# A change to a kernel

A Trainium2 kernel in Tile. Each change is traced through the code before it is run; then its result is given, and at the end why.

## The inputs

From the reference program:

~~~python
kernel_name = 'mk_recurrent_d1_jaxref_r2_96d178'
~~~

The reference program's inputs, by name, type and shape:

~~~text
L0_attn_x: float32 [8, 1024, 512]
L0_attn_local_qkv_w: float32 [512, 384]
L0_attn_sparse_qkv_w: float32 [512, 384]
L0_attn_memory_bank: float32 [64, 128]
L0_attn_memory_proj_w: float32 [512, 128]
L0_attn_mem_out_w: float32 [256, 128]
L0_attn_mem_out_b: float32 [128]
L0_attn_pred_in_w: float32 [512, 128]
L0_attn_pred_in_b: float32 [128]
L0_attn_pred1_w: float32 [128, 256]
L0_attn_pred1_b: float32 [256]
L0_attn_pred2_w: float32 [256, 128]
L0_attn_pred2_b: float32 [128]
L0_attn_warboss_w: float32 [512, 512]
L0_attn_warboss_b: float32 [512]
L0_ffn_w1: float32 [512, 2048]
L0_ffn_b1: float32 [2048]
L0_ffn_w2: float32 [2048, 512]
L0_ffn_b2: float32 [512]
~~~

## The kernel

This version passes the check below. Lines that stand in the diff are not repeated here, as marked.

~~~python
from contextlib import ExitStack
import concourse.bass as bass
import concourse.tile as tile
from concourse import mybir
from concourse.bass import ts
from concourse.masks import make_identity
from concourse._compat import with_exitstack
F32 = mybir.dt.float32
AF = mybir.ActivationFunctionType
ALU = mybir.AluOpType
AX = mybir.AxisListType
PSUM = bass.MemoryType.PSUM
P = 128
LOWEST = -3.4028234663852886e38
@with_exitstack
def kernel_body(
    ctx: ExitStack,
    tc: tile.TileContext,
    x: bass.AP,
    local_qkv_w: bass.AP,
    sparse_qkv_w: bass.AP,
    memory_bank: bass.AP,
    memory_proj_w: bass.AP,
    mem_out_w: bass.AP,
    mem_out_b: bass.AP,
    pred_in_w: bass.AP,
    pred_in_b: bass.AP,
    pred1_w: bass.AP,
    pred1_b: bass.AP,
    pred2_w: bass.AP,
    pred2_b: bass.AP,
    warboss_w: bass.AP,
    warboss_b: bass.AP,
    ffn_w1: bass.AP,
    ffn_b1: bass.AP,
    ffn_w2: bass.AP,
    ffn_b2: bass.AP,
    out: bass.AP,
):
    nc = tc.nc
    B, S, D = x.shape
    HD = local_qkv_w.shape[1] // 3
    M = memory_bank.shape[0]
    W = ffn_w1.shape[1]
    assert HD == P and D % P == 0 and S % 512 == 0
    NT = S // P
    NP = NT // 2
    NG = NT // 4
    T = 2 * P
    ND = D // P
    NW = W // P
    WC = 2
    NWC = NW // WC
    KTOP = max(1, int(S * 0.1))
    ROUNDS = (KTOP + 7) // 8
    SCALE = HD ** (-0.5)
    EPS = 1e-05
    LOCAL, SPARSE = 0, 1
# ... lines 59 to 67 stand in the diff
            self.engine = engine
        def __getattr__(self, name):
            made = getattr(self.engine, name)
            def issue(*args, **kwargs):
                r = made(*args, **kwargs)
                before = last.get(self.engine)
                if before is not None:
                    tc.add_manual_dep(
                        r.ins,
                        before,
                        mybir.DependencyInfo(
                            mybir.DependencyClass.NoSync, mybir.DependencyReason.DATA
                        ),
                        reason="in_order",
                    )
                last[self.engine] = r.ins.name
                return r
            return issue
# ... lines 86 to 93 stand in the diff
        clock["pe"] += columns
        while rounds and clock["dve"] < clock["pe"]:
            cost = next(rounds[0], None)
            if cost is None:
                rounds.pop(0)
            else:
                clock["dve"] = max(clock["dve"], clock["pe"] - 1600) + cost
    def on(engine, columns):
        clock[engine] = max(clock[engine], clock["pe"]) + columns
    def after(engine, more=SLACK):
        return clock[engine] + more
    def is_ready(c):
        return c[0]() if callable(c[0]) else c[0] <= clock["pe"]
    def run(until):
        while not until():
            for c in chains:
                if is_ready(c):
                    due = next(c[1], None)
                    if due is None:
                        chains.remove(c)
                    else:
                        c[0] = due
                    break
            else:
                columns = next(filler, None) if may_fill() else None
                if columns is not None:
# ... lines 120 to 126 stand in the diff
        chains.append([due, generator])
    def matmul(out, lhsT, rhs, start, stop, columns):
        pe.matmul(out, lhsT, rhs, start=start, stop=stop)
        tick(columns)
    def transpose(out, in_, ident):
        pe.transpose(out, in_, ident)
        tick(P // 2)
    def accumulate(ps, lhs, rhs, columns):
        n = len(lhs)
        for c in range(n):
            matmul(ps, lhs[c], rhs[c], c == 0, c == n - 1, columns)
# ... lines 138 to 160 stand in the diff
        pool.dma_start(out=t, in_=v)
        return t
    NB = NW + 5
    brow = sb.tile([NB, P], F32, tag="tmp", name="brow", bufs=3)
    at = 0
    for v in (ffn_b1, mem_out_b, pred_in_b, pred1_b, pred2_b):
        n = v.shape[0] // P
        pool.dma_start(out=brow[at : at + n, :], in_=v.rearrange("(c p) -> c p", p=P))
        at += n
# ... lines 170 to 189 stand in the diff
    bankT = const.tile([P, M], F32, tag="bankT", name="bankT")
    bank_mo = const.tile([M, HD], F32, tag="bank_mo", name="bank_mo")
    B_MO, B_PI, B_P1, B_P2 = NW, NW + 1, NW + 2, NW + 4
    def bcol(c):
        return biasT[:, c : c + 1]
    def turn_constants():
        pt = ring("pt_b", (P, 4, P))
        transpose(pt[:, 0, :NB], brow, ident[:NB, :NB])
        transpose(pt[:, 1, :M], bank, ident[:M, :M])
        act.copy(biasT, pt[:, 0, :NB])
        copy(bankT, pt[:, 1, :M], 300)
        yield after("act")
        pt = ring("pt_bm", (P, P))
        matmul(pt[:M, :], bankT, w_mo[:, 1, :], True, True, HD)
        copy(bank_mo, pt[:M, :], 200)
        done.add("constants")
    done = set()
    stats = {}
    xnT = {}
    qT = {}
    kT = {}
    vv = {}
    def needs(*keys):
        return lambda: all(k in done for k in keys)
    def ln_stats(b, j, t):
        if j == 0:
            mv = small.tile([P, NT, 2], F32, tag="mv", name=f"mv_{b}")
            rs = small.tile([P, NT], F32, tag="rs", name=f"rs_{b}")
            stats[b] = (mv, rs)
        st = small.tile([P, 6], F32, tag="st", name=f"st_{b}_{j}")
        dve.bn_stats(out=st, in_=t)
        dve.bn_aggr(out=stats[b][0][:, j, :], in_=st)
        on("dve", 540)
    def ln_rstd(b, j0, j1):
        mv, rs = stats[b]
        n = j1 - j0
        ve = small.tile([P, NT], F32, tag="ve", name=f"ve_{b}_{j0}")
        sd = small.tile([P, NT], F32, tag="sd", name=f"sd_{b}_{j0}")
        y = rs[:, j0:j1]
        dve.tensor_scalar_add(ve[:, :n], mv[:, j0:j1, 1], EPS)
        act.activation(sd[:, :n], ve[:, :n], AF.Sqrt)
        dve.reciprocal(y, sd[:, :n])
        dve.tensor_mul(sd[:, :n], y, y)
        dve.tensor_mul(sd[:, :n], sd[:, :n], ve[:, :n])
        dve.tensor_scalar(sd[:, :n], sd[:, :n], -0.5, 1.5, ALU.mult, ALU.add)
        dve.tensor_mul(y, y, sd[:, :n])
        on("dve", 1800)
    def ln_apply(b, j, t):
        mv, rs = stats[b]
        dve.tensor_scalar(t, t, mv[:, j, 0:1], rs[:, j : j + 1], ALU.subtract, ALU.mult)
        on("dve", 330)
        return after("dve")
    def turn_tokens(b, j, t):
        g = j // 4
        if j % 4 == 0:
            xnT[b, g] = sb.tile([P, ND, 512], F32, tag="xnT", name=f"xnT_{b}_{g}", bufs=3)
        pt = ring(f"ptx_{b}_{j}", (P, ND, P))
        for c in range(ND):
# ... lines 248 to 266 stand in the diff
        for j in range(2):
# ... lines 268 to 274 stand in the diff
    def pair_xnT(b, p):
        return [xnT[b, p // 2][:, c, ts(p % 2, T)] for c in range(ND)]
    def project_q(b, p):
        qT[b, p] = sb.tile([P, 2, T], F32, tag="qT", name=f"qT_{b}_{p}", bufs=2)
# ... lines 279 to 352 stand in the diff
    heads = {}
    def scores(b, i, h, s):
        for c in range(S // 512):
            ps = ring(f"sc_{b}_{i}_{h}_{c}", (P, 512))
            matmul(
                ps, qT[b, i // 2][:, h, ts(i % 2, P)], kT[b][:, h, ts(c, 512)], True, True, 512
            )
            copy(s[:, ts(c, 512)], ps, 360)
    def normalize(e, total, name):
        r = small.tile([P, 1], F32, tag="r", name=f"r_{name}", bufs=4)
        dve.reciprocal(r, total)
        on("dve", 100)
        yield after("dve", 100)
        act.activation(e, e, AF.Copy, scale=r)
        on("act", 690)
# ... lines 368 to 373 stand in the diff
            for k in range(4):
                transpose(pt[:, k, :], e[:, ts(4 * c + k, P)], ident)
            copy(probsT[b, i // 2, h][:, ts(c, 4), ts(i % 2, P)], pt, 360)
            yield clock["pe"] + 300
        done.add(("pT", b, i, h))
    def attend(b, p, h):
        ps = ring(f"pa_{b}_{p}_{h}", (P, T))
        accumulate(
            ps,
            [vv[b][:, k, h, :] for k in range(NT)],
            [probsT[b, p, h][:, k, :] for k in range(NT)],
            T,
        )
        o = sb.tile([P, T], F32, tag=f"head{h}", name=f"head_{b}_{p}_{h}")
        copy(o, ps, 220)
# ... lines 389 to 396 stand in the diff
        yield after("act")
        nm = small.tile([P, 1], F32, tag="nm", name=f"nml_{b}_{i}", bufs=4)
        dve.tensor_reduce(nm, e, AX.X, ALU.max, negate=True)
        on("dve", 740)
        yield after("dve", 100)
        total = small.tile([P, 1], F32, tag="total", name=f"totl_{b}_{i}", bufs=4)
        act.activation(e, e, AF.Exp, bias=nm, accum_out=total)
        on("act", 780)
        yield after("act", 100)
# ... lines 406 to 412 stand in the diff
    def sparse_scores(b, i):
        s = sb.tile([P, S], F32, tag="s", name=f"s_{b}_{i}", bufs=2)
        scores(b, i, SPARSE, s)
        return s
    def sparse_select(b, i, s, o):
        ROUND = 1552
        top = small.tile([P, 8], F32, tag="top", name=f"top_{b}_{i}_0", bufs=4)
        dve.max(out=top, in_=s)
        nm = small.tile([P, 1], F32, tag="nm", name=f"nms_{b}_{i}", bufs=4)
        dve.tensor_scalar_mul(nm, top[:, 0:1], -1.0)
        yield ROUND // 2
        o["nm"] = nm
        left = sb.tile([P, S], F32, tag="left", name=f"left_{b}_{i}")
        for r in range(1, ROUNDS):
            dve.match_replace(
                out=left, in_to_replace=top, in_values=s if r == 1 else left, imm_value=LOWEST
            )
            top = small.tile([P, 8], F32, tag="top", name=f"top_{b}_{i}_{r}", bufs=4)
            dve.max(out=top, in_=left)
            yield ROUND
        while "e" not in o:
            yield 100
        e = o["e"]
        last_one = KTOP - 1 - 8 * (ROUNDS - 1)
        total = small.tile([P, 1], F32, tag="total", name=f"tots_{b}_{i}", bufs=4)
        dve.scalar_tensor_tensor(
            out=e,
            in0=s,
            scalar=top[:, last_one : last_one + 1],
            in1=e,
            op0=ALU.is_ge,
            op1=ALU.mult,
            accum_out=total,
        )
# ... lines 447 to 460 stand in the diff
        act.activation(e, s, AF.Exp, bias=o["nm"])
# ... lines 462 to 480 stand in the diff
        ps = ring(f"pms_{n}", (P, 2, M))
        for j in range(2):
            matmul(ps[:, j, :], xp[:, ts(j, P)], bankT, True, True, M)
        e = small.tile([P, 2, M], F32, tag="em", name=f"em_{n}", bufs=1)
        copy(e, ps, 150)
        yield after("act")
        nm = small.tile([P, 2], F32, tag="nmm", name=f"nmm_{n}")
        dve.tensor_reduce(nm, e, AX.X, ALU.max, negate=True)
        on("dve", 150)
        yield after("dve", 100)
        total = small.tile([P, 2], F32, tag="totm", name=f"totm_{n}")
        for j in range(2):
            act.activation(
                e[:, j, :], e[:, j, :], AF.Exp, bias=nm[:, j : j + 1],
                accum_out=total[:, j : j + 1],
            )
            on("act", 230)
        yield after("act", 200)
        r = small.tile([P, 2], F32, tag="rm", name=f"rm_{n}")
        dve.reciprocal(r, total)
        for j in range(2):
            dve.tensor_scalar_mul(e[:, j, :], e[:, j, :], r[:, j : j + 1])
        on("dve", 300)
        yield after("dve")
        pt = ring(f"ptm_{n}", (P, 2, P))
        for j in range(2):
            transpose(pt[:M, j, :], e[:, j, :], ident)
        eT = tmp(f"emT_{n}")
        copy(eT[:M, :], pt[:M].rearrange("p j t -> p (j t)"), 220)
        yield after("act")
        ps = ring(f"pmo_{n}", (P, T))
        accumulate(ps, [w_mo[:, 0, :], bank_mo[:M, :]], [xp, eT[:M, :]], T)
        o = sb.tile([P, T], F32, tag="head2", name=f"head_{n}_2")
        act.activation(o, ps, AF.Identity, bias=bcol(B_MO))
# ... lines 515 to 524 stand in the diff
        yield after("act")
        ps = ring(f"pp1_{n}", (P, 2, T))
        for c in range(2):
            matmul(ps[:, c, :], w_p1[:, 0, ts(c, P)], hi, True, True, T)
        hs = [tmp(f"h1_{n}_{c}") for c in range(2)]
        for c in range(2):
            act.activation(hs[c], ps[:, c, :], AF.Gelu, bias=bcol(B_P1 + c))
            on("act", 600)
        yield after("act")
        ps = ring(f"pp2_{n}", (P, T))
        accumulate(ps, [w_p2[:, c, :] for c in range(2)], hs, T)
        o = sb.tile([P, T], F32, tag="head3", name=f"head_{n}_3")
        act.activation(o, ps, AF.Identity, bias=bcol(B_P2))
        on("act", 260)
# ... lines 539 to 563 stand in the diff
            t = load_x("xs", b, j)
            yield clock["pe"] + 4 * 1500
            ln_stats(b, j, t)
            yield clock["pe"] + STEP // 3
        ln_rstd(b, 0, NT)
        done.add(("rstd", b))
    def prepare_tokens(b):
# ... lines 571 to 597 stand in the diff
            for j in four:
                ln_stats(0, j, first_x[j])
            ln_rstd(0, 4 * g, 4 * g + 4)
            due = [ln_apply(0, j, first_x[j]) for j in four]
            for j in four:
# ... lines 603 to 619 stand in the diff
        now = begin + n * STEP
        run(lambda: clock["pe"] >= now)
        start(local(b, i))
        if i == 0:
            start(project_values(b), now + 1000)
            if b + 1 < B:
                start(prepare_stats(b + 1), now + 2000)
        if i == 4 and b + 1 < B:
            start(prepare_tokens(b + 1))
        if i % 2:
            if i + 1 < NT:
                def next_q(b=b, p=p):
                    project_q(b, p + 1)
# ... lines 633 to 641 stand in the diff
        if n + 1 < B * NT:
            start(sparse(*divmod(n + 1, NT)), now + int(0.6 * STEP))
    run(needs(("out", B - 1, NP - 1)))
_INS = [
    'L0_attn_x', 'L0_attn_local_qkv_w', 'L0_attn_sparse_qkv_w', 'L0_attn_memory_bank',
    'L0_attn_memory_proj_w', 'L0_attn_mem_out_w', 'L0_attn_mem_out_b', 'L0_attn_pred_in_w',
    'L0_attn_pred_in_b', 'L0_attn_pred1_w', 'L0_attn_pred1_b', 'L0_attn_pred2_w',
    'L0_attn_pred2_b', 'L0_attn_warboss_w', 'L0_attn_warboss_b', 'L0_ffn_w1', 'L0_ffn_b1',
    'L0_ffn_w2', 'L0_ffn_b2',
]
_OUTS = [((8, 1024, 512), 'float32')]
def kernel(**inputs):
    import numpy as _np
    import concourse.bacc as _bacc
    import concourse.tile as _tile
    from concourse import mybir as _mybir
    from concourse.bass_utils import run_bass_kernel_spmd as _run
    nc = _bacc.Bacc("TRN2", target_bir_lowering=False, num_devices=1)
    arrays, args = {}, []
    for name in _INS:
        a = _np.ascontiguousarray(inputs[name])
        arrays[f"in_{name}_dram"] = a
        args.append(nc.dram_tensor(f"in_{name}_dram", a.shape, _mybir.dt.from_np(a.dtype), kind="ExternalInput").ap())
    for i, (shape, dtype) in enumerate(_OUTS):
        dt = _mybir.dt.from_np(_np.dtype(dtype))
        args.append(nc.dram_tensor(f"out_{i}_dram", shape, dt, kind="ExternalOutput").ap())
    with _tile.TileContext(nc) as tc:
        kernel_body(tc, *args)
    r = _run(nc, [arrays], core_ids=[0])
    got = tuple(r.results[0][f"out_{i}_dram"] for i in range(len(_OUTS)))
    return got[0]
~~~

## The check

Each version is built for the chip and then run in the instruction-level simulator with its race detector on. The run must end, and the outputs must be finite and agree with the reference within bounds. A version can fail by a data race, a semaphore race, a deadlock, NaN or inf, wrong values, a read of memory that it has not written, or a refusal by the build. The simulator fills memory that was never written with NaN and refuses most reads of bytes that still belong to an earlier tile. Tile gives a tile its slot at its first write; tiles of one tag take their slots in the order in which the code first writes them, while other ready work may be reordered; a deadlock over slots is found when the kernel is built.

## Change 1, to the kernel above

~~~diff
--- before.py
+++ after.py
@@ -59,9 +59,9 @@
     const = ctx.enter_context(tc.tile_pool(name="const", bufs=1))
     sb = ctx.enter_context(tc.tile_pool(name="sb", bufs=1))
     small = ctx.enter_context(tc.tile_pool(name="small", bufs=2))
+    dram = ctx.enter_context(tc.tile_pool(name="dram", bufs=1, space=bass.MemoryType.DRAM))
     ps_r = ctx.enter_context(tc.tile_pool(name="ps_r", bufs=4, space=PSUM))
-    ps_up = ctx.enter_context(tc.tile_pool(name="ps_up", bufs=2, space=PSUM))
-    ps_f = ctx.enter_context(tc.tile_pool(name="ps_f", bufs=1, space=PSUM))
+    ps_f = ctx.enter_context(tc.tile_pool(name="ps_f", bufs=4, space=PSUM))
     last = {}
     class InOrder:
         def __init__(self, engine):
@@ -86,8 +86,9 @@
     pe, act, dve, pool, sp = (
         InOrder(e) for e in (nc.tensor, nc.scalar, nc.vector, nc.gpsimd, nc.sync)
     )
-    clock = {"pe": 0, "act": 0, "dve": 0}
+    clock = {"pe": 0, "act": 0, "dve": 0, "pool": 0}
     SLACK = 400
+    stuck = [0]
     rounds = []
     chains = []
     def tick(columns):
@@ -120,7 +121,10 @@
                     tick(columns)
                 else:
                     times = [c[0] for c in chains if not callable(c[0])]
-                    if not times and not rounds and not any(map(is_ready, chains)):
+                    if times or rounds or any(map(is_ready, chains)):
+                        stuck[0] = 0
+                    stuck[0] += 1
+                    if stuck[0] > 100:
                         raise RuntimeError("nothing is due")
                     tick(max(1, min(times + [clock["pe"] + 200]) - clock["pe"]))
     def start(generator, due=0):
@@ -138,23 +142,52 @@
     def copy(out, ps, columns):
         act.copy(out, ps)
         on("act", columns)
+    def on_pool(op, out, in0, in1):
+        getattr(pool, op)(out, in0, in1)
+        n = 1
+        for d in out.shape[1:]:
+            n *= d
+        on("pool", 60 + int(1.42 * n))
     def ring(name, shape):
         return ps_r.tile(list(shape), F32, tag="r", name=name)
     ident = const.tile([P, P], F32, tag="ident", name="ident")
     make_identity(nc, ident)
-    def load_x(name, b, j):
-        t = sb.tile([P, D], F32, tag="x", name=f"{name}_{b}_{j}", bufs=4)
+    def load_x(name, b, j, tag="x"):
+        t = sb.tile([P, D], F32, tag=tag, name=f"{name}_{b}_{j}", bufs=1 if tag == "x" else 2)
         sp.dma_start(out=t, in_=x[b, ts(j, P), :])
         return t
-    first_x = [load_x("xl", 0, j) for j in range(4)]
-    w_qkv = const.tile([P, ND, 2, 3 * HD], F32, tag="w_qkv", name="w_qkv")
-    for h, w in ((SPARSE, sparse_qkv_w), (LOCAL, local_qkv_w)):
-        sp.dma_start(out=w_qkv[:, :, h, :], in_=w.rearrange("(c p) n -> p c n", p=P))
+    lent = [0]
+    def can_borrow(n):
+        return lambda: lent[0] + n <= 2
+    def borrow(name, *parts):
+        lent[0] += 1
+        t = sb.tile([P, ND, 2 * HD], F32, tag="ws", name=name, bufs=2)
+        at = 0
+        for w in parts:
+            v = w.rearrange("(c p) n -> p c n", p=P)
+            if v.shape[1] == ND:
+                sp.dma_start(out=t[:, :, at : at + v.shape[2]], in_=v)
+                at += v.shape[2]
+            else:
+                t = t.rearrange("p c n -> p (c n)").rearrange("p (c n) -> p c n", n=v.shape[2])
+                sp.dma_start(out=t, in_=v)
+        return t
+    def give_back(n=1):
+        lent[0] -= n
+    qkv = (local_qkv_w, sparse_qkv_w)
+    AHEAD = 8000
+    def borrow_qkv(name, which):
+        return borrow(name, *[w[:, which * HD : (which + 1) * HD] for w in qkv])
+    first_x = [load_x("xl", 0, j, ("o", "xr")[j // 2]) for j in range(4)]
+    first_k = borrow_qkv("wk_0", 1)
+    for h in range(2):
         t = sb.tile([P, 2, D], F32, tag="s", name=f"xl_0_{h}", bufs=2)
         for k in range(2):
-            j = len(first_x)
-            sp.dma_start(out=t[:, k], in_=x[0, ts(j, P), :])
+            sp.dma_start(out=t[:, k], in_=x[0, ts(4 + 2 * h + k, P), :])
             first_x.append(t[:, k])
+    w_q = const.tile([P, ND, 2, HD], F32, tag="w_q", name="w_q")
+    for h in range(2):
+        sp.dma_start(out=w_q[:, :, h, :], in_=qkv[h][:, :HD].rearrange("(c p) n -> p c n", p=P))
     def load_const(name, ap):
         v = ap.rearrange("(c p) n -> p c n", p=P)
         t = const.tile([P, v.shape[1], v.shape[2]], F32, tag=name, name=name)
@@ -170,20 +203,10 @@
     bank = const.tile([M, HD], F32, tag="bank", name="bank")
     pool.dma_start(out=bank, in_=memory_bank)
     w_mo = load_const("w_mo", mem_out_w)
-    w1 = const.tile([P, ND, W], F32, tag="w1", name="w1")
-    w1v = ffn_w1.rearrange("(c p) n -> p c n", p=P)
-    w2 = const.tile([P, NW, D], F32, tag="w2", name="w2")
-    w2v = ffn_w2.rearrange("(c p) n -> p c n", p=P)
-    for c in range(4):
-        pool.dma_start(out=w1[:, :, ts(c, W // 4)], in_=w1v[:, :, ts(c, W // 4)])
-        pool.dma_start(out=w2[:, ts(c, NW // 4), :], in_=w2v[:, ts(c, NW // 4), :])
     b2 = const.tile([P, D], F32, tag="b2", name="b2")
     pool.dma_start(out=b2, in_=ffn_b2.partition_broadcast(P))
-    w_mp = load_const("w_mp", memory_proj_w)
-    w_pi = load_const("w_pi", pred_in_w)
     w_p1 = load_const("w_p1", pred1_w)
     w_p2 = load_const("w_p2", pred2_w)
-    w_wb = load_const("w_wb", warboss_w)
     wb = const.tile([P, D], F32, tag="wb", name="wb")
     pool.dma_start(out=wb, in_=warboss_b.partition_broadcast(P))
     biasT = const.tile([P, NB], F32, tag="biasT", name="biasT")
@@ -248,19 +271,19 @@
             transpose(pt[:, c, :], t[:, ts(c, P)], ident)
         copy(xnT[b, g][:, :, ts(j % 4, P)], pt, 360)
         done.add(("xnT", b, j))
-    def project_k(b, g, h):
+    def project_k(b, g, h, w):
         if b not in kT:
             kT[b] = sb.tile([P, 2, S], F32, tag="kT", name=f"kT_{b}")
         ps = ring(f"pk_{b}_{g}_{h}", (P, 512))
         accumulate(
             ps,
-            [w_qkv[:, c, h, HD : 2 * HD] for c in range(ND)],
+            [w[:, c, ts(h, HD)] for c in range(ND)],
             [xnT[b, g][:, c, :] for c in range(ND)],
             512,
         )
         copy(kT[b][:, h, ts(g, 512)], ps, 360)
         done.add(("k", b, g, h))
-    def project_v(b, q):
+    def project_v(b, q, w):
         if q == 0:
             vv[b] = sb.tile([P, NT, 2, HD], F32, tag="v", name=f"v_{b}")
         ps = ring(f"pv_{b}_{q}", (P, 2, 2, HD))
@@ -268,7 +291,7 @@
             accumulate(
                 ps[:, j],
                 [xnT[b, q // 2][:, c, ts(2 * (q % 2) + j, P)] for c in range(ND)],
-                [w_qkv[:, c, :, 2 * HD :] for c in range(ND)],
+                [w[:, c, :] for c in range(ND)],
                 2 * HD,
             )
         copy(vv[b][:, ts(q, 2)], ps, 360)
@@ -279,74 +302,193 @@
         ps = ring(f"pq_{b}_{p}", (P, 2, T))
         for h in range(2):
             accumulate(
-                ps[:, h, :], [w_qkv[:, c, h, :HD] for c in range(ND)], pair_xnT(b, p), T
+                ps[:, h, :], [w_q[:, c, h, :] for c in range(ND)], pair_xnT(b, p), T
             )
         act.activation(qT[b, p], ps, AF.Copy, scale=SCALE)
         on("act", 360)
         done.add(("q", b, p))
+    H = D // 2
+    GROUPS = B * NG
+    def plan():
+        LAG = 3
+        for g in range(GROUPS):
+            for k in range(NWC):
+                yield "up", g, k
+                if k >= LAG:
+                    yield "down", 2 * g, k - LAG
+            for k in range(NWC - LAG, NWC):
+                yield "down", 2 * g, k
+            for k in range(NWC):
+                yield "down", 2 * g + 1, k
+    order_of_chunks = list(plan())
+    w_dram = {
+        (kind, k): dram.tile([P, 7, H], F32, tag=f"{kind}_{k}", name=f"w_{kind}_{k}_dram")
+        for kind in ("up", "down")
+        for k in range(NWC)
+    }
+    w_tiles = {}
+    w1v = ffn_w1.rearrange("(h c p) (u k n) -> p h c u k n", h=2, p=P, u=2, n=P)
+    w2v = ffn_w2.rearrange("(h k p) n -> p h k n", h=2, p=P)
+    def halves(ap):
+        return ap.rearrange("p (c n) -> p c n", c=2)
+    def load_chunk(at):
+        if at >= len(order_of_chunks):
+            return
+        kind, n, k = order_of_chunks[at]
+        w = sb.tile([P, 7, H], F32, tag="w", name=f"w_{kind}_{n}_{k}", bufs=4)
+        w_tiles[kind, n, k] = w
+        if n:
+            sp.dma_start(out=w, in_=w_dram[kind, k])
+            return
+        extra = sb.tile([P, H], F32, tag="tmp", name=f"x_{kind}_{k}", bufs=3)
+        if kind == "up":
+            for slot, u, h in ((0, 0, 0), (1, 0, 1), (4, 1, 1)):
+                sp.dma_start(out=halves(w[:, slot]), in_=w1v[:, h, :, u, k])
+            sp.dma_start(out=halves(extra), in_=w1v[:, 0, :, 1, k])
+            on_pool("tensor_add", w[:, 5], extra, w[:, 4])
+            on_pool("tensor_sub", w[:, 2], w[:, 5], w[:, 0])
+            on_pool("tensor_sub", w[:, 3], w[:, 0], extra)
+            on_pool("tensor_sub", w[:, 6], w[:, 1], w[:, 2])
+        else:
+            for slot, h, d in ((0, 0, 0), (1, 1, 0), (6, 1, 1)):
+                sp.dma_start(out=w[:, slot], in_=w2v[:, h, k, ts(d, H)])
+            sp.dma_start(out=extra, in_=w2v[:, 0, k, H:])
+            on_pool("tensor_sub", w[:, 5], extra, w[:, 0])
+            on_pool("tensor_sub", w[:, 2], w[:, 6], w[:, 5])
+            on_pool("tensor_sub", w[:, 3], w[:, 6], extra)
+            on_pool("tensor_sub", w[:, 4], w[:, 1], w[:, 2])
+        sp.dma_start(out=w_dram[kind, k], in_=w)
+    def twice(ap):
+        return ap.unsqueeze(1).to_broadcast([P, 2, H])
+    def add_products(m):
+        on_pool("tensor_add", m[:, 1:3], m[:, 1:3], twice(m[:, 0]))
+        on_pool("tensor_add", m[:, 3:7:3], m[:, 3:7:3], twice(m[:, 2]))
+        on_pool("tensor_add", m[:, 6], m[:, 6], m[:, 5])
+        on_pool("tensor_add", m[:, 4:6], m[:, 4:6], twice(m[:, 3]))
     gate = {}
-    at_pair = [0, 0]
+    tokens = {}
+    hidden = {}
+    operands = {}
+    wants = [lambda: True]
     def may_fill():
-        b, p = at_pair
-        return b == B or needs("constants", ("xnT", b, 2 * p), ("xnT", b, 2 * p + 1))()
+        return wants[0]()
+    def token_sums(g):
+        b, q = divmod(g, NG)
+        if g:
+            yield needs(("up", g - 1), *[("xnT", b, 4 * q + j) for j in range(4)])
+            yield after("act", 0)
+        t = sb.tile([P, 4, 2, T], F32, tag="t", name=f"t_{g}")
+        xs = xnT[b, q]
+        b11, b12, b21, b22 = (xs[:, ts(h, 2), ts(j, T)] for h in range(2) for j in range(2))
+        on_pool("tensor_sub", t[:, 0], b12, b11)
+        on_pool("tensor_sub", t[:, 1], b22, t[:, 0])
+        on_pool("tensor_sub", t[:, 2], b22, b12)
+        on_pool("tensor_sub", t[:, 3], b21, t[:, 1])
+        yield after("pool")
+        tokens[g] = (b11, b21, t[:, 1], t[:, 2], t[:, 3], t[:, 0], b22)
+    def hidden_units(g, k, m):
+        add_products(m)
+        yield after("pool")
+        for j, slots in enumerate(((1, 4), (6, 5))):
+            h = sb.tile([P, 2, T], F32, tag=f"h{j}", name=f"h_{2 * g + j}_{k}", bufs=(4, NWC)[j])
+            for u in range(2):
+                act.activation(h[:, u], m[:, slots[u]], AF.Relu, bias=bcol(k + NWC * u))
+                on("act", 280)
+            hidden[2 * g + j, k] = h
+        units_made[0] += 1
+    units_made = [0]
+    sums_made = [0]
+    downs_made = [0]
+    def hidden_sums():
+        for _, n, k in [c for c in order_of_chunks if c[0] == "down"]:
+            yield lambda: (n, k) in hidden and sums_made[0] < downs_made[0] + 3
+            yield after("act", 0)
+            h = hidden.pop((n, k))
+            a11, a21, a12, a22 = (h[:, u, ts(j, P)] for u in range(2) for j in range(2))
+            s = sb.tile([P, 4, P], F32, tag="hs", name=f"hs_{n}_{k}", bufs=3)
+            on_pool("tensor_add", s[:, 0], a21, a22)
+            on_pool("tensor_sub", s[:, 1], s[:, 0], a11)
+            on_pool("tensor_sub", s[:, 2], a11, a21)
+            on_pool("tensor_sub", s[:, 3], a12, s[:, 1])
+            operands[n, k] = (a11, a12, s[:, 1], s[:, 2], a22, s[:, 0], s[:, 3])
+            sums_made[0] += 1
+            due = after("pool")
+            wanted_at[n, k] = due
+    wanted_at = {}
+    def make_gate(n, m):
+        add_products(m)
+        gs = [m[:, 1:7:5], m[:, 4:6]]
+        for g in gs:
+            on_pool("tensor_add", g, g, b2.rearrange("p (h n) -> p h n", h=2))
+        yield after("pool")
+        for g in gs:
+            act.activation(g, g, AF.Silu)
+            on("act", 360)
+        b, p = divmod(n, NP)
+        gate[b, p] = gs
+        done.add(("gate", b, p))
     def feed_forward():
-        hidden = {}
-        acc = {}
-        def up(b, p, c):
-            at_pair[:] = b, p
-            ps = ps_up.tile([P, WC, T], F32, tag="up", name=f"ph_{b}_{p}_{c}")
-            h = sb.tile([P, WC, T], F32, tag="h", name=f"h_{b}_{p}_{c}", bufs=4)
-            rhs = pair_xnT(b, p)
-            for k in range(WC):
-                w = WC * c + k
-                for d in range(ND):
+        sums = []
+        for at, (kind, n, k) in enumerate(order_of_chunks):
+            if kind == "up":
+                wants[0] = lambda: (
+                    "constants" in done and n in tokens and units_made[0] > n * NWC + k - 2
+                )
+            else:
+                wants[0] = lambda: (n, k) in operands and wanted_at[n, k] <= clock["pe"] and (
+                    k < NWC - 1 or n == 0 or ("out", *divmod(n - 1, NP)) in done
+                )
+            yield 0
+            if kind == "down":
+                wants[0] = lambda: True
+            load_chunk(at + 3)
+            w = w_tiles.pop((kind, n, k))
+            if kind == "up":
+                m = sb.tile([P, 7, T], F32, tag="u", name=f"u_{n}_{k}", bufs=2)
+            elif k == NWC - 1:
+                m = sb.tile([P, 7, H], F32, tag="m", name=f"m_{n}")
+            for i in range(7):
+                if kind == "up":
+                    if i % 2 == 0:
+                        ps = ring(f"ph_{n}_{k}_{i}", (P, 2, T))
+                    for c in range(2):
+                        pe.matmul(
+                            ps[:, i % 2], halves(w[:, i])[:, c], tokens[n][i][:, c],
+                            start=c == 0, stop=c == 1,
+                        )
+                        yield T
+                else:
+                    if i % 2 == 0:
+                        if k == 0:
+                            sums.append(
+                                ps_f.tile([P, 2, H], F32, tag="f", name=f"f_{n}_{i}")
+                            )
+                        ps = sums[i // 2]
                     pe.matmul(
-                        ps[:, k, :], w1[:, d, ts(w, P)], rhs[d], start=d == 0, stop=d == ND - 1
+                        ps[:, i % 2], operands[n, k][i], w[:, i],
+                        start=(k == 0 and i % 2 == 0), stop=(k == NWC - 1),
+                        skip_group_check=True,
                     )
-                    yield T
-            for k in range(WC):
-                act.activation(h[:, k, :], ps[:, k, :], AF.Relu, bias=bcol(WC * c + k))
-                on("act", 280)
-            hidden[b, p, c] = h
-        def down(b, p, c):
-            if c == 0:
-                acc[b, p] = ps_f.tile([P, 2, D], F32, tag="f", name=f"f_{b}_{p}")
-            h = hidden.pop((b, p, c))
-            for k in range(WC):
-                w = WC * c + k
-                for j in range(2):
-                    pe.matmul(
-                        acc[b, p][:, j, :], h[:, k, ts(j, P)], w2[:, w, :],
-                        start=(w == 0), stop=(w == NW - 1),
-                    )
-                    yield D
-            if c == NWC - 1:
-                g = sb.tile([P, 2, D], F32, tag="g", name=f"g_{b}_{p}")
-                for j in range(2):
-                    dve.tensor_add(g[:, j], acc[b, p][:, j], b2)
-                    on("dve", 420)
-                act.activation(g, g, AF.Silu)
-                on("act", 700)
-                gate[b, p] = g
-                done.add(("gate", b, p))
-        before = None
-        for b in range(B):
-            for p in range(NP):
-                yield 0
-                at_pair[:] = b, p
-                yield 0
-                yield from up(b, p, 0)
-                if before:
-                    yield from down(*before, NWC - 1)
-                yield from up(b, p, 1)
-                for c in range(2, NWC):
-                    yield from up(b, p, c)
-                    yield from down(b, p, c - 2)
-                yield from down(b, p, NWC - 2)
-                before = (b, p)
-        at_pair[:] = B, 0
-        yield from down(*before, NWC - 1)
+                    yield H
+                if (i % 2 or i == 6) and (kind == "up" or k == NWC - 1):
+                    a = i - i % 2
+                    copy(m[:, a : i + 1], ps[:, : i + 1 - a], 180 * (i + 1 - a))
+            if kind == "up":
+                start(hidden_units(n, k, m))
+                if k == NWC - 1:
+                    tokens.pop(n)
+                    done.add(("up", n))
+                    if n + 1 < GROUPS:
+                        start(token_sums(n + 1))
+            else:
+                operands.pop((n, k))
+                downs_made[0] += 1
+                if k == NWC - 1:
+                    sums = []
+                    start(make_gate(n, m))
     filler = feed_forward()
+    for at in range(3):
+        load_chunk(at)
     next(filler)
     probs = {}
     probsT = {}
@@ -368,6 +510,8 @@
         yield after("act")
     def transpose_probs(b, i, h, e):
         if i % 2 == 0:
+            if (b, i) != (0, 0):
+                yield needs(("head", *divmod(b * NP + i // 2 - 1, NP), h))
             probsT[b, i // 2, h] = sb.tile([P, NT, T], F32, tag=f"pT{h}", name=f"pT_{b}_{i}_{h}")
         for c in range(NT // 4):
             pt = ring(f"ptp_{b}_{i}_{h}_{c}", (P, 4, P))
@@ -389,8 +533,11 @@
         heads[b, p, h] = o
         done.add(("head", b, p, h))
     def before_pair(b, p):
-        return [] if (b, p) == (0, 0) else [("out", *divmod(b * NP + p - 1, NP))]
+        return [] if (b, p) == (0, 0) else [("joined", *divmod(b * NP + p - 1, NP))]
     def local(b, i):
+        yield needs(("q", b, i // 2), *[("k", b, g, LOCAL) for g in range(NG)])
+        if (b, i) != (0, 0):
+            yield needs(("pT", *divmod(b * NT + i - 1, NT), LOCAL))
         e = sb.tile([P, S], F32, tag="el", name=f"el_{b}_{i}")
         scores(b, i, LOCAL, e)
         done.add(("local scores", b, i))
@@ -406,7 +553,7 @@
         yield from normalize(e, total, f"l_{b}_{i}")
         yield from transpose_probs(b, i, LOCAL, e)
         if i % 2:
-            yield needs(*before_pair(b, i // 2))
+            yield needs(("v", b), *before_pair(b, i // 2))
             yield clock["pe"] + SLACK
             attend(b, i // 2, LOCAL)
         done.add(("local", b, i))
@@ -447,14 +594,16 @@
         yield ROUND // 2
         o["total"] = total
     def sparse(b, i):
+        n = b * NT + i
         yield needs(("q", b, i // 2), *[("k", b, g, SPARSE) for g in range(NG)])
+        if n > 1:
+            yield needs(("chosen", n - 2))
         yield clock["pe"] + SLACK
         s = sparse_scores(b, i)
         yield after("act")
         o = {}
         rounds.append(sparse_select(b, i, s, o))
         yield lambda: "nm" in o
-        n = b * NT + i
         if n:
             yield needs(("pT", *divmod(n - 1, NT), SPARSE))
         e = sb.tile([P, S], F32, tag="es", name=f"es_{b}_{i}")
@@ -462,19 +611,20 @@
         on("act", 670)
         o["e"] = e
         yield lambda: "total" in o
+        done.add(("chosen", n))
         yield after("dve", 100)
         yield from normalize(e, o["total"], f"s_{b}_{i}")
         yield from transpose_probs(b, i, SPARSE, e)
         if i % 2:
             yield clock["pe"] + SLACK
+            yield needs(("v", b), *before_pair(b, i // 2))
             attend(b, i // 2, SPARSE)
-            start(finish_pair(b, i // 2))
     def tmp(name):
         return sb.tile([P, T], F32, tag="tmp", name=name, bufs=3)
-    def memory_head(b, p):
+    def memory_head(b, p, w):
         n = f"{b}_{p}"
         ps = ring(f"pmp_{n}", (P, T))
-        accumulate(ps, [w_mp[:, c, :] for c in range(ND)], pair_xnT(b, p), T)
+        accumulate(ps, [w[:, c, :HD] for c in range(ND)], pair_xnT(b, p), T)
         xp = tmp(f"xp_{n}")
         copy(xp, ps, 220)
         yield after("act")
@@ -515,10 +665,10 @@
         on("act", 260)
         heads[b, p, 2] = o
         done.add(("head", b, p, 2))
-    def prediction_head(b, p):
+    def prediction_head(b, p, w):
         n = f"{b}_{p}"
         ps = ring(f"ppi_{n}", (P, T))
-        accumulate(ps, [w_pi[:, c, :] for c in range(ND)], pair_xnT(b, p), T)
+        accumulate(ps, [w[:, c, HD:] for c in range(ND)], pair_xnT(b, p), T)
         hi = tmp(f"hi_{n}")
         act.activation(hi, ps, AF.Identity, bias=bcol(B_PI))
         on("act", 260)
@@ -539,25 +689,38 @@
         heads[b, p, 3] = o
         done.add(("head", b, p, 3))
     def finish_pair(b, p):
-        yield needs(("gate", b, p), *[("head", b, p, h) for h in range(4)])
+        yield needs(*[("head", b, p, h) for h in (LOCAL, 2, 3)])
+        if (b, p) != (0, 0):
+            yield needs(("out", *divmod(b * NP + p - 1, NP)))
+        yield can_borrow(2)
+        done.add(("borrowed", b, p))
+        both = [borrow(f"wb_{b}_{p}_{k}", warboss_w[ts(k, T), :]) for k in range(2)]
+        xs = [load_x("xr", b, 2 * p + j, "xr") for j in range(2)]
+        yield clock["pe"] + AHEAD
+        yield needs(("head", b, p, SPARSE))
         yield after("act")
         order = (LOCAL, 2, 3, SPARSE)
-        g = gate.pop((b, p))
+        os = []
         for j in range(2):
-            xi = load_x("xr", b, 2 * p + j)
             ps = ring(f"po_{b}_{p}_{j}", (P, D))
             accumulate(
                 ps,
                 [heads[b, p, h][:, ts(j, P)] for h in order],
-                [w_wb[:, h, :] for h in order],
+                [both[h // 2][:, h % 2, :] for h in order],
                 D,
             )
-            yield clock["pe"] + 200
-            dve.tensor_add(ps, ps, wb)
-            dve.tensor_mul(g[:, j], g[:, j], ps)
-            on("dve", 830)
-            pool.tensor_add(xi, xi, g[:, j])
-            pool.dma_start(out=out[b, ts(2 * p + j, P), :], in_=xi)
+            o = sb.tile([P, D], F32, tag="o", name=f"o_{b}_{p}_{j}", bufs=2)
+            copy(o, ps, 360)
+            on_pool("tensor_add", o, o, wb)
+            os.append(o)
+        give_back(2)
+        done.add(("joined", b, p))
+        yield needs(("gate", b, p))
+        yield after("act")
+        for j, o in enumerate(os):
+            on_pool("tensor_mul", halves(o), halves(o), gate[b, p][j])
+            on_pool("tensor_add", xs[j], xs[j], o)
+            pool.dma_start(out=out[b, ts(2 * p + j, P), :], in_=xs[j])
         done.add(("out", b, p))
     def prepare_stats(b):
         for j in range(NT):
@@ -571,27 +734,38 @@
         yield needs(("rstd", b))
         for j in range(NT):
             if j == 4:
-                yield lambda: at_pair[0] == b or at_pair[1] >= 2
-                yield needs(("out", b - 1, 1))
+                yield needs(
+                    ("up", (b - 1) * NG), ("head", b - 1, 1, 2), ("head", b - 1, 1, 3),
+                    *[("up", (b - 1) * NG - 1)] * (b > 1),
+                )
                 yield clock["pe"] + 8000
             t = load_x("xl", b, j)
-            yield clock["pe"] + 1500
+            yield clock["pe"] + AHEAD // 2
             yield ln_apply(b, j, t)
             turn_tokens(b, j, t)
             yield clock["pe"] + STEP // 8
     def project_keys(b):
+        yield can_borrow(1)
+        w = borrow_qkv(f"wk_{b}", 1)
+        yield clock["pe"] + AHEAD
         yield needs(("local scores", b - 1, NT - 1), ("xnT", b, NT - 1))
         for h in (SPARSE, LOCAL):
             for g in range(NG):
-                project_k(b, g, h)
+                project_k(b, g, h, w)
                 yield clock["pe"] + 700
+        give_back()
         project_q(b, 0)
     def project_values(b):
+        yield can_borrow(1)
+        w = borrow_qkv(f"wv_{b}", 2)
+        yield clock["pe"] + AHEAD
         if b:
             yield needs(("head", b - 1, NP - 1, SPARSE), ("head", b - 1, NP - 1, LOCAL))
         for q in range(NT // 2):
-            project_v(b, q)
+            project_v(b, q, w)
             yield clock["pe"] + 700
+        give_back()
+        done.add(("v", b))
     def first_tokens():
         for g in range(NG):
             four = range(4 * g, 4 * g + 4)
@@ -603,17 +777,20 @@
                 yield due[j % 4]
                 turn_tokens(0, j, first_x[j])
             yield after("act", 200)
-            project_k(0, g, SPARSE)
+            project_k(0, g, SPARSE, first_k)
             if g == 0:
                 project_q(0, 0)
                 start(turn_constants())
-    STEP = int(0.985 * (12400 + NW * (ND * T + 2 * D) // 2))
+                start(token_sums(0))
+                start(hidden_sums())
+    STEP = int(0.985 * (12415 + NWC * (2 * 7 * T + 2 * 7 * H) // 4))
     start(first_tokens())
     start(sparse(0, 0))
     run(needs(("k", 0, NG - 1, SPARSE)))
     for g in range(NG):
-        project_k(0, g, LOCAL)
-    begin = clock["pe"] + 1000
+        project_k(0, g, LOCAL, first_k)
+    give_back()
+    begin = clock["pe"] + 20000
     for n in range(B * NT):
         b, i = divmod(n, NT)
         p = i // 2
@@ -633,9 +810,16 @@
                     yield 0
                 start(next_q(), now + STEP // 4)
             def two_heads(b=b, p=p):
+                if (b, p) != (0, 0):
+                    yield needs(("borrowed", *divmod(b * NP + p - 1, NP)))
+                yield can_borrow(1)
+                w = borrow(f"wmp_{b}_{p}", memory_proj_w, pred_in_w)
+                yield clock["pe"] + AHEAD
                 yield needs(*before_pair(b, p))
-                yield from prediction_head(b, p)
-                yield from memory_head(b, p)
+                yield from prediction_head(b, p, w)
+                yield from memory_head(b, p, w)
+                give_back()
+                start(finish_pair(b, p))
             start(two_heads(), now + 1500)
         if i == NT - 1 and b + 1 < B:
             start(project_keys(b + 1), now + 1500)
~~~

### Trace

1. Hunks in order.
 - Pools: a DRAM pool is added, `ps_up` goes, `ps_f` gets 4 buffers.
 - Issue loop: a "pool" clock and a `stuck` counter.
 - Loads: `on_pool`; tag "x" falls to 1 buffer; tags "o" and "xr"; `borrow` over tag "ws" (2); `w_q`; resident `w1`, `w2`, `w_mp`, `w_pi`, `w_wb` go.
 - Projections: `project_k` and `project_v` take a borrowed tile.
 - FFN: a seven-product block scheme with tags w(4), t(1), u(2), h0(4), h1(8), hs(3), m(1), f(4).
 - Gates: new `needs` in local, sparse, probs, heads and preparation.
 - `finish_pair` moves its `wb` add and its gate multiply from VectorE to GpSimd.

2. Is the up algebra right? In `w`: slot 0=A11, 1=A12, 4=A22, extra=A21. Then `w5`=A21+A22=S1, `w2`=S1−A11=S2, `w3`=A11−A21=S3, `w6`=A12−S2=S4. Tokens are (b11, b21, T2, T3, b21−T2, T1, b22), with T1=b12−b11, T2=b22−T1, T3=b22−b12. `add_products` gives m1=P0+P1=C11, m2=P0+P2=U2, m3=U2+P3=U3, m6=U2+P6+P5=C12, m4=U3+P4=C21, m5=U3+P5=C22. `((1, 4), (6, 5))` selects j=0: C11, C21 and j=1: C12, C22. The bias `bcol(k + NWC * u)` matches `(u k n)`.

3. The down algebra: slots 0=B11, 1=B21, 6=B22, extra=B12; w5=T1, w2=T2, w3=B22−B12, w4=B21−T2. Operands are (a11, a12, S2, S3, a22, S1, S4), product for product the same. Summing products over k before the linear post-add is valid. `m[:, 1:7:5]` is slots 1 and 6, the first 128 tokens; `m[:, 4:6]` is the others. Values agree.

4. PSUM: 4 + 4 tiles of 2×256×4 = 2048 B fill eight banks. Does `start=(k == 0 and i % 2 == 0)` lose a half? The Trainium skill's PSUM page says a first matmul clears the bits of the whole bank and that a later matmul overwrites where a bit is clear. At k=0, i=0 clears, and i=1 writes clear columns and overwrites; i=6 starts its own bank. At k=1..7 every bit is set and all accumulate. No second start falls in an open bank. In the up tile, i=1's start clears bits of i=0's finished half, whose data stays.

5. GpSimd and PSUM: could `on_pool` name a PSUM operand? `m` and `o` are filled by `copy(...)` on ScalarE first; t, hs, w, b2, wb and xs are SBUF. None does.

6. SBUF in bytes, with D=512, S=1024, W=2048 and M=64 from the printed inputs.
 - const: 512+4096+512+1024+2048+1024+1024+2048+96+256+512 = 13152.
 - sb: x 2048, ws 8192, o 4096, xr 4096, s 8192, left+el+es 12288, tmp 3072, xnT 24576, kT 8192, v 8192, qT 4096, pT 16384, heads 4096, w 28672, t 8192, u 14336, m 7168, h0 8192, h1 16384, hs 6144 = 196608.
 - small, padded to 32 B: mv 128, four of 64, four of 128, three of 64, em 512 = 1600.
 Total 211360 against about 212,800. It fits by about 1,450 B.

7. Slot reuse in the FFN. w: `load_chunk(at + 3)` runs after all matmuls of at−1, so four slots suffice. u: `units_made > n*NWC+k-2` puts the readers of k−2 before the writer of k. h0: unit k reuses k−4, whose `down` stands before up k. h1: eight per group, and the previous group's odd downs precede the next group's ups. hs: `sums_made < downs_made + 3`. t: token_sums(g+1) starts after ("up", g). m: the last down waits for out(n−1). All readers stand earlier in the code.

8. Tag "tmp" has brow, x_up_0, x_up_1, then x_up_2 before brow is read. Can SP stick? x_up_0's GpSimd readers are already issued, so a slot frees. Even waiting for brow would end, since turn_constants needs only loads issued earlier.

9. The ring: `ph` now stays open over yields while chains take ring tiles. Only the filler keeps one open; chains write and copy without a yield, so three other slots keep turning, and slots come from a free set.

10. DRAM chunks: n=0 writes all seven slots (three by DMA, four by GpSimd) before `sp.dma_start(out=w_dram[kind, k], in_=w)`; n≥1 reads the same key. Both DMAs sit on one queue, which does not order this read after the write, but these are pool tiles, so the read-after-write gets a tracked wait.

11. Tags o, xr, heads, pT, s: `finish_pair` needs the previous "out"; attend needs "joined", after the po matmuls; probsT needs the previous head; s needs ("chosen", n-2). Tag x with one buffer: `prepare_tokens` starts after all stats of its b, and its eight trips of roughly 8000 columns, started at i=4 with STEP = 26349, end well before the next b's stats of the batch after.

12. xnT(b,0) reuses (b−2,1), yet the up gate stands only at j == 4. Is its last up issued by j=0? up(2b−3) is due near step 8b−9, and j=0 comes at step 8b−4 or later. The drift is about 400 columns a step, about one step in 64, so five steps of margin hold. For (b,1) the gate names up and both heads of (b−1,0).

13. Borrow cycle: project_values(b) holds one ws while waiting for head(b−1,3), which needs joined(b−1,2), hence two free ws. This cycle needs finish_pair(b−1,2) unborrowed at step 8. That pair has its local and other heads near step 6, and out(b−1,1) near 4.5, so it borrows before project_keys starts at step 7. The lent counts are given back after the readers. The warboss view is [P,2,512], and `both[h // 2][:, h % 2]` is row block h.

14. Weighing: algebra, banks and slots close. The riskiest new access is the odd-i accumulation with no start, closed by the bank-wide clear of `i % 2 == 0`; next are the roughly 1,450 spare bytes and the borrow timing, where a miss would be a failure at build. The forecast is that it passes.

Verdict before the run: it passes the check (chance of passing: 77 in 100).

### Result

The version deadlocked.

~~~text
DeadlockException: Deadlock detected!
Tile xl_3_6_8035 (needed by I-8036, InstDMACopy from kernel.py::72) is waiting for a slot of tag 'x' of pool 'sb' (bufs=1); all of that tag's slots are held by xs_4_0_8024.
If the tiles on a line above must be live at the same time, raise bufs= for their tag or give some of them another tag.
  line 852, in kernel: with _tile.TileContext(nc) as tc:
~~~

## Trying a fix

xl_3_6, written by DMA I-8036, waits for the one slot of tag 'x', which xs_4_0 holds. The change cut bufs=4 to 1, while `prepare_stats(4)`, started by clock at b=3, i=0, met an unfinished `prepare_tokens(3)`; step 11's clock estimate is wrong. xs_4_0 loads, then xl_3_6. `ln_apply(3, 6)` is due after 4000 columns and `ln_stats` of xs_4_0 after 6000. VectorE is held in order, so the release stands behind an apply that awaits its own load. Two tiles would need 2048 B more, and step 6 leaves about 1,450. So stats must wait for the previous batch's last token tile; the reverse wait, ("rstd", b), exists. The same slip, order left to the clock, is gated for xnT, kT and the weight borrows, which later tokens can hold longer.

~~~diff
--- before.py
+++ after.py
@@ -601,4 +601,5 @@
         yield clock["pe"] + SLACK
         s = sparse_scores(b, i)
+        done.add(("sparse scores", b, i))
         yield after("act")
         o = {}
@@ -724,4 +725,5 @@
         done.add(("out", b, p))
     def prepare_stats(b):
+        yield needs(("xnT", b - 1, NT - 1))
         for j in range(NT):
             t = load_x("xs", b, j)
@@ -733,4 +735,6 @@
     def prepare_tokens(b):
         yield needs(("rstd", b))
+        if b > 1:
+            yield needs(("up", (b - 1) * NG - 1), ("joined", b - 2, NP - 1))
         for j in range(NT):
             if j == 4:
@@ -746,8 +750,11 @@
             yield clock["pe"] + STEP // 8
     def project_keys(b):
+        yield needs(("borrowed", b - 1, 1))
         yield can_borrow(1)
         w = borrow_qkv(f"wk_{b}", 1)
         yield clock["pe"] + AHEAD
-        yield needs(("local scores", b - 1, NT - 1), ("xnT", b, NT - 1))
+        yield needs(
+            ("local scores", b - 1, NT - 1), ("sparse scores", b - 1, NT - 1), ("xnT", b, NT - 1)
+        )
         for h in (SPARSE, LOCAL):
             for g in range(NG):
@@ -757,4 +764,6 @@
         project_q(b, 0)
     def project_values(b):
+        if b:
+            yield needs(("borrowed", b - 1, NP - 2))
         yield can_borrow(1)
         w = borrow_qkv(f"wv_{b}", 2)
~~~

Every xs load of batch b now follows the last read of batch b-1's xl tiles, and ("rstd", b) already orders the other way, so tag x has no interleaved owners. The added waits name only earlier work, and no tile grows. The risk is later work meeting a gate that stands in a left-out line, or another tag's deadlock that this one hid. Passing is more likely than not. Chance of passing: 66 in 100.

The patched version read memory that it had not written, or went out of bounds.

~~~text
RuntimeError: Attempt to read data for sbuf tensor xnT_4_1_10254 (id: 1813) accessed memory that's potentially conflicting with
  - xnT_3_0_7241 (line 268, id: 1270)
~~~

### A second try, on top of the first

The first fault is gone: the kernel now builds, and a fault it hid shows, which the later tokens of the first try may also have brought out. A read of xnT_4_1 touches bytes that still belong to xnT_3_0. With bufs=3, the order 3_0, 3_1, 4_0, 4_1 gives 4_1 the slot of 3_0, so its reader ran before `turn_tokens` had filled all four token blocks. Two readers have no wait: `next_q` calls `project_q(b, p + 1)` by clock alone, and `project_values` waits for the previous heads, not for ("xnT", b, 7). The message does not say which one read. Both get the wait. `two_heads` at p=0 has the same gap. `next_q` also needs the earlier q and the score readers of its qT slot, and the j == 4 gate lacks ("q", b - 1, 1).

~~~diff
--- before.py
+++ after.py
@@ -741,4 +741,5 @@
                 yield needs(
                     ("up", (b - 1) * NG), ("head", b - 1, 1, 2), ("head", b - 1, 1, 3),
+                    ("q", b - 1, 1),
                     *[("up", (b - 1) * NG - 1)] * (b > 1),
                 )
@@ -765,5 +766,5 @@
     def project_values(b):
         if b:
-            yield needs(("borrowed", b - 1, NP - 2))
+            yield needs(("borrowed", b - 1, NP - 2), ("xnT", b, NT - 1))
         yield can_borrow(1)
         w = borrow_qkv(f"wv_{b}", 2)
@@ -816,4 +817,11 @@
             if i + 1 < NT:
                 def next_q(b=b, p=p):
+                    yield needs(
+                        ("q", b, p), ("xnT", b, 2 * p + 2), ("xnT", b, 2 * p + 3)
+                    )
+                    if p:
+                        yield needs(
+                            ("local scores", b, 2 * p - 1), ("sparse scores", b, 2 * p - 1)
+                        )
                     project_q(b, p + 1)
                     yield 0
@@ -825,5 +833,5 @@
                 w = borrow(f"wmp_{b}_{p}", memory_proj_w, pred_in_w)
                 yield clock["pe"] + AHEAD
-                yield needs(*before_pair(b, p))
+                yield needs(("xnT", b, 2 * p + 1), *before_pair(b, p))
                 yield from prediction_head(b, p, w)
                 yield from memory_head(b, p, w)
~~~

Each printed reader of xnT now follows the copies that fill its columns, and each new q tile follows the scores that read its slot's last owner. The waits name the same batch's tokens or earlier work. Values wait before borrowing, so they hold no weight tile over that wait. No tile grows. What remains is a further order left to the clock, or a cycle among the growing set of waits. Chance of passing: 72 in 100.

The patched version passed the check.

The pass confirms the set of waits; the patched version was not run on a chip. For the check it cures both faults. Stats no longer overlap the previous batch's token pass, which a lock per tile could have kept in part. The borrow, kT, `two_heads` and qT waits were not tested alone. Try 1 states the order of `ln_apply(3, 6)` and `ln_stats` as fact: it holds only for loads under 2000 columns apart, a distance that the message does not show.

## Why change 1 failed

The check prints that a deadlock over slots is found at the build; a tile holds its slot until its readers have run. The earlier kernel passed with four buffers on `x`. Chunk loads queued behind the waiting token load on SP could close a similar ring.

The second fault has another rule: a reader waits for writes that stand before it in the code. A reader issued before the copy that fills its columns has nothing to wait for, and finds the slot's earlier bytes.

On a chip. The build stops while the instructions are being ordered, so no program exists and nothing reaches a chip.

The trace in hindsight. Step 11 failed: "its eight trips of roughly 8000 columns, started at i=4 with STEP = 26349, end well before the next b's stats of the batch after". It took distance in time for order, and started the trips too early.

With the printed delays and step 11's STEP, which rests on W = 2048, a stats trip is 6000 + 8783 = 14783 columns. Eight end 120264 columns after the start of the batch's first step, counting the 2000 offset; i=4 is at 105396. Token trips of 4000 + 3293 plus the 8000 pause add 66344, giving 186608. The next stats begin at 212792. That leaves 26184 columns, about one step, before the gate at `j == 4`, the `ln_apply` waits and chain delays. Nothing enforced it, and by batch 3 it was gone; which delay used it is not shown.

Step 12 asked whether the old readers of an xnT slot were issued in time, but no step asked whether the new readers follow the new writers. `next_q` was started at `now + STEP // 4` with no `needs`, and `project_values` named only the previous heads. Step 14 says that "algebra, banks and slots close"; for the slot of `x` that is false, and both gaps are left out of its risks.

The patched version puts `needs` in these places. With `bufs=1` and two generators that each yield between load and reader, the first missing one was visible.

To carry over. When a tag shared by several generators is cut to one buffer, look for a `needs` that keeps each generator's load-to-reader span apart from the others' loads, in both directions; a column count between them is no order. Ask the same of every reader of a tile that another generator fills: once a wait delays the writer, a reader started by the clock can overtake it.
